# A change to a kernel

A Trainium2 kernel in Tile. Each change is traced through the code before it is run; then its result is given, and at the end why.

## The inputs

From the reference program:

~~~python
kernel_name = 'mk_prb_d2_jaxref_r8_78e25d'
~~~

The reference program's inputs, by name, type and shape:

~~~text
L0_attn_x: float32 [8, 256, 256]
L0_attn_Wq: float32 [256, 256]
L0_attn_Wk: float32 [256, 256]
L0_attn_Wv: float32 [256, 256]
L0_attn_Wo: float32 [256, 256]
L0_ffn_gate_w: float32 [8, 256]
L0_ffn_shared_wg: float32 [352, 256]
L0_ffn_shared_wu: float32 [352, 256]
L0_ffn_shared_wd: float32 [256, 352]
L0_ffn_exp_wg: float32 [8, 176, 256]
L0_ffn_exp_wu: float32 [8, 176, 256]
L0_ffn_exp_wd: float32 [8, 256, 176]
L1_attn_W_d_q: float32 [85, 256]
L1_attn_b_d_q: float32 [85]
L1_attn_q_norm_g: float32 [85]
L1_attn_q_norm_b: float32 [85]
L1_attn_W_u_q: float32 [256, 85]
L1_attn_b_u_q: float32 [256]
L1_attn_W_d_kv: float32 [136, 256]
L1_attn_b_d_kv: float32 [136]
L1_attn_kv_norm_g: float32 [128]
L1_attn_kv_norm_b: float32 [128]
L1_attn_W_u_kv: float32 [384, 128]
L1_attn_b_u_kv: float32 [384]
L1_attn_W_o: float32 [256, 256]
L1_attn_b_o: float32 [256]
L1_ffn_gate_W_packed: int32 [2048, 128]
L1_ffn_gate_scales: float32 [2048, 8]
L1_ffn_up_W_packed: int32 [2048, 128]
L1_ffn_up_scales: float32 [2048, 8]
L1_ffn_down_W_packed: int32 [256, 1024]
L1_ffn_down_scales: float32 [256, 64]
~~~

## The kernel

This version passes the check below.

~~~python
from contextlib import ExitStack
import numpy as np
import concourse.bass as bass
import concourse.tile as tile
from concourse import mybir
from concourse._compat import with_exitstack
F32 = mybir.dt.float32
F32R = mybir.dt.float32r
F16 = mybir.dt.float16
BF16 = mybir.dt.bfloat16
I32 = mybir.dt.int32
U8 = mybir.dt.uint8
FP8E5 = mybir.dt.float8e5
AF = mybir.ActivationFunctionType
ALU = mybir.AluOpType
AX = mybir.AxisListType
PSUM = bass.MemoryType.PSUM
DRAM = bass.MemoryType.DRAM
NT = 16
NB = 4
NE = 8
NSLOT = 39
EPS = 1e-5
def _emit(main, sides):
    st = [[g, n, t0, t1, 0, True] for g, n, t0, t1 in sides]
    p = 0.0
    for c in main:
        p += c
        for e in st:
            while e[5] and p >= e[2] and e[4] < e[1] * min(1.0, (p - e[2]) / (e[3] - e[2])):
                e[4] += 1
                e[5] = next(e[0], None) is not None
    for e in st:
        for _ in e[0]:
            pass
def _chain(*gens):
    for g in gens:
        yield from g
S2, S1 = 18, 13
@with_exitstack
def tile_model(ctx: ExitStack, tc: tile.TileContext, a: dict, out: bass.AP):
    nc = tc.nc
    keep = ctx.enter_context(tc.tile_pool(name="keep", bufs=1))
    work = ctx.enter_context(tc.tile_pool(name="work", bufs=2))
    psum = ctx.enter_context(tc.tile_pool(name="psum", bufs=2, space=PSUM))
    dram = ctx.enter_context(tc.tile_pool(name="dram", bufs=1, space=DRAM))
    def f(ap):
        return ap.bitcast(F32)
    def s2(name, shape=(128, 512), dt=F32):
        return work.tile(list(shape), dt, name=name, tag="s2", bufs=S2)
    def s1(name, shape=(128, 256), dt=F32):
        return work.tile(list(shape), dt, name=name, tag="s1", bufs=S1)
    def s0(name, shape, dt):
        return work.tile(list(shape), dt, name=name, tag="s0", bufs=8)
    def bank(tag, shape=(128, 512)):
        return psum.tile(list(shape), F32, name="ps" + tag, tag=tag, bufs={"A": 3, "G": 3, "Y": 2}[tag])
    def load(pool, name, dtype=F32, tag=None):
        t = pool.tile(list(a[name].shape), dtype, name=name, tag=tag or name)
        nc.sync.dma_start(out=t, in_=a[name])
        return t
    def mm3(ps, lhs, rhs, start, stop):
        nc.tensor.matmul(ps, lhsT=lhs[0], rhs=rhs[0], start=start, stop=False)
        nc.tensor.matmul(ps, lhsT=lhs[0], rhs=rhs[1], start=False, stop=False)
        nc.tensor.matmul(ps, lhsT=lhs[1], rhs=rhs[0], start=False, stop=stop)
    def split(hi, lo, src, lo_eng, hi_eng=None):
        if hi_eng is nc.vector:
            nc.vector.tensor_copy(hi, src)
        else:
            nc.scalar.copy(hi, src)
        if lo_eng is nc.gpsimd:
            nc.gpsimd.tensor_tensor(lo, src, f(hi), ALU.subtract)
        else:
            nc.vector.tensor_tensor(lo, src, f(hi), ALU.subtract)
    def center(dst, src):
        st = work.tile([128, 6], F32, name="st", tag="st", bufs=4)
        nc.vector.bn_stats(st, src)
        mv = work.tile([128, 2], F32, name="mv", tag="mv", bufs=4)
        nc.vector.bn_aggr(mv, st)
        rs = work.tile([128, 2], F32, name="rs", tag="rs", bufs=4)
        nc.gpsimd.tensor_scalar(rs[:, 0:1], mv[:, 1:2], EPS, None, ALU.add)
        nc.gpsimd.tensor_tensor(rs[:, 1:2], rs[:, 0:1], neghalf, ALU.pow)
        nc.vector.tensor_scalar(dst, src, mv[:, 0:1], rs[:, 1:2], ALU.subtract, ALU.mult)
    x_res = keep.tile([128, NT, 256], F32, name="x_res")
    xv = a["x"].rearrange("(t p) h -> p t h", p=128)
    outv = out.rearrange("(t p) h -> p t h", p=128)
    for i in range(2):
        nc.sync.dma_start(out=x_res[:, 2 * i : 2 * i + 2, :], in_=xv[:, 2 * i : 2 * i + 2, :])
    ident = load(keep, "ident")
    neghalf = keep.tile([128, 1], F32, name="neghalf")
    nc.gpsimd.memset(neghalf, -0.5)
    w12 = keep.tile([128, 2, NT], F32, name="w12")
    slot = keep.tile([128, 2, NT], I32, name="slot")
    tok = keep.tile([128, NSLOT], I32, name="tok")
    eidx = keep.tile([1, NSLOT], I32, name="eidx")
    xn_d = dram.tile([2048, 256], F32, name="xn_d")
    ys_d = dram.tile([NSLOT * 128, 256], F32, name="ys_d")
    wgu_d = dram.tile([2, 2, 128, 2, 1024], F32, name="wgu_d")
    wd_d = dram.tile([8, 128, 2, 2, 256], F32, name="wd_d")
    dq_d = dram.tile([NB, 96, 16, 512], BF16, name="dq_d")
    dk_d = dram.tile([NB, 96, 16, 512], BF16, name="dk_d")
    big = ctx.enter_context(tc.tile_pool(name="big", bufs=1))
    def region(tag, shape, dt=F32R, bufs=1):
        return big.tile(list(shape), dt, name="r" + tag, tag=tag, bufs=bufs)
    def xT_tile(tag):
        return region(tag, [128, 2, 2, 512], bufs=2)
    early = ExitStack()
    rt = early.enter_context(tc.tile_pool(name="rt", bufs=1, side="right"))
    wr1 = region("R1", [128, 4352])
    gu = [wr1[:, 1408 * x : 1408 * x + 1408].rearrange("p (k m) -> p k m", k=2) for x in range(2)]
    sd = [wr1[:, 2816 + 768 * x : 2816 + 768 * x + 768].rearrange("p (c h) -> p c h", c=3) for x in range(2)]
    gw = rt.tile([128, 2, 2, 8], F32R, name="gw")
    rw_raw = s1("raw", (128, 2, 8))
    nc.sync.dma_start(out=rw_raw, in_=a["w_rt"])
    split(gw[:, :, 0, :], gw[:, :, 1, :], rw_raw, nc.vector)
    graw = {}
    for c in range(2):
        for k in range(2):
            raw = s2("raw", (128, 352))
            nc.sync.dma_start(out=raw, in_=a["w_shgu"][:, k, 352 * c : 352 * c + 352])
            graw[k, c] = raw
    def shared_gu_split(c):
        for k in range(2):
            split(gu[0][:, k, 352 * c : 352 * c + 352], gu[1][:, k, 352 * c : 352 * c + 352], graw[k, c], nc.vector if c == 0 else nc.gpsimd)
    for b in range(1, NB):
        nc.sync.dma_start(out=x_res[:, 4 * b : 4 * b + 4, :], in_=xv[:, 4 * b : 4 * b + 4, :])
    def shared_down_weights():
        for c in range(3):
            raw = s1("raw")
            nc.sync.dma_start(out=raw, in_=a["w_shd"][:, c])
            split(sd[0][:, c], sd[1][:, c], raw, nc.gpsimd)
            yield 1
    revi = load(rt, "revi")
    first0 = load(rt, "first0")
    ut = load(rt, "ut", F16)
    iot = load(rt, "iot", F16)
    jio = load(rt, "jio", F16)
    ids = load(rt, "ids")
    jrow = load(rt, "jrow")
    ones = rt.tile([128, NE], F32, name="ones")
    nc.vector.memset(ones, 1.0)
    onesh = rt.tile([128, 128], F16, name="onesh")
    nc.vector.memset(onesh, 1.0)
    lg = rt.tile([128, NT, NE], F32, name="lg")
    eg = [region(f"G{x}", [128, 5632]) for x in range(2)]
    egv = [e.rearrange("p (e k m) -> p e k m", e=NE, k=2) for e in eg]
    ed = [region(f"D{x}", [128, 4096]) for x in range(2)]
    edv = [e.rearrange("p (e k m) -> p e k m", e=NE, k=2) for e in ed]
    def routed_weights():
        for e in range(NE):
            for k in range(2):
                raw = s2("raw", (128, 352))
                nc.sync.dma_start(out=raw, in_=a["w_egu"][:, e, k])
                split(egv[0][:, e, k], egv[1][:, e, k], raw, nc.gpsimd)
                yield 0.3
            raw = s2("raw", (88, 2, 256))
            nc.sync.dma_start(out=raw, in_=a["w_ed"][:, e])
            split(edv[0][:88, e], edv[1][:88, e], raw, nc.gpsimd)
            yield 0.3
    xT = {}
    def norm_block(b, first):
        x_ = xT_tile("XA" if not first or b < 2 else "XB")
        xT[(first, b)] = (x_[:, 0], x_[:, 1])
        tps = [bank("A"), bank("A")]
        for i in range(4):
            t = 4 * b + i
            xn = s1("xn")
            center(xn, x_res[:, t, :])
            if first:
                nc.sync.dma_start(out=xn_d[128 * t : 128 * t + 128, :], in_=xn)
            for k in range(2):
                src = xn[:, 128 * k : 128 * k + 128]
                if not first:
                    src = xn.rearrange("p (h two) -> p two h", two=2)[:, k, :]
                nc.tensor.transpose(tps[k][:, 128 * i : 128 * i + 128], src, ident)
            yield 0.22
        for k in range(2):
            split(x_[:, 0, k, :], x_[:, 1, k, :], tps[k], nc.vector)
        if first:
            yield 0.0
            lp = bank("A")
            for k in range(2):
                nc.tensor.matmul(lp[:16], lhsT=gw[:, k].rearrange("p x e -> p (x e)"), rhs=x_[:, 0, k, :], start=k == 0, stop=False)
                nc.tensor.matmul(lp[:8], lhsT=gw[:, k, 0, :], rhs=x_[:, 1, k, :], start=False, stop=k == 1)
            l16 = s2("l16", (16, 512))
            nc.scalar.copy(l16, lp[:16])
            yield 0.86
            lt = bank("A", (128, 4, 2, 8))
            for i in range(4):
                nc.tensor.transpose(lt[:, i].rearrange("p x e -> p (x e)"), l16[:, 128 * i : 128 * i + 128], ident[:16, :16])
            lo8 = s1("lo8", (128, 4, 8))
            nc.vector.tensor_copy(lo8, lt[:, :, 1, :])
            nc.vector.tensor_tensor(lg[:, 4 * b : 4 * b + 4, :], lt[:, :, 0, :], lo8, ALU.add)
            yield 0.2
    def proj(ps, w, c0, m, xt):
        for k in range(2):
            mm3(ps[:m], (w[0][:, k, c0 : c0 + m], w[1][:, k, c0 : c0 + m]), (xt[0][:, k, :], xt[1][:, k, :]), k == 0, k == 1)
    hT = {}
    def shared_up(b):
        xt = xT[(True, b)]
        hT[b] = []
        for c in range(3):
            m = 96 if c == 2 else 128
            g = bank("G")
            proj(g, gu, 128 * c, m, xt)
            sg = s2("sg")
            nc.scalar.activation(sg[:m], g[:m], AF.Silu)
            yield 1.3
            u = bank("G")
            proj(u, gu, 352 + 128 * c, m, xt)
            nc.vector.tensor_tensor(sg[:m], sg[:m], u[:m], ALU.mult)
            hh, hl = s2("hh", dt=F32R), s2("hl", dt=F32R)
            split(hh[:m], hl[:m], sg[:m], nc.gpsimd)
            hT[b].append((hh, hl))
            yield 1.3
    def shared_down(b):
        for i in range(4):
            sl = slice(128 * i, 128 * i + 128)
            yp = bank("Y")
            for c in range(3):
                m = 96 if c == 2 else 128
                mm3(yp[:, :256], [h[:m, sl] for h in hT[b][c]], [w[:m, c] for w in sd], c == 0, c == 2)
            t = 4 * b + i
            nc.vector.tensor_tensor(x_res[:, t, :], x_res[:, t, :], yp[:, :256], ALU.add)
            yield 1.0
    def routing():
        shp = [128, NT, NE]
        def T(name, dt=F32, s=shp):
            return rt.tile(s, dt, name=name)
        revb = revi.unsqueeze(1).to_broadcast(shp)
        ex = T("ex")
        nc.scalar.activation(ex, lg, AF.Exp, scale=-1.0)
        nc.vector.tensor_scalar(ex, ex, 1.0, None, ALU.add)
        sc = T("sc")
        nc.vector.reciprocal(sc, ex)
        yield 0.4
        ms, ohs = [], []
        cur = sc
        for k in range(2):
            m = T(f"m{k}", s=[128, NT])
            nc.vector.tensor_reduce(m, cur, AX.X, ALU.max)
            eq = rt.tile(shp, F32, name="eq", tag="tmp", bufs=2)
            nc.vector.tensor_tensor(eq, cur, m.unsqueeze(2).to_broadcast(shp), ALU.is_equal)
            yield 0.4
            nc.vector.tensor_tensor(eq, eq, revb, ALU.mult)
            r1 = T(f"r1{k}", s=[128, NT])
            nc.vector.tensor_reduce(r1, eq, AX.X, ALU.max)
            yield 0.4
            oh = T(f"oh{k}")
            nc.vector.tensor_tensor(oh, r1.unsqueeze(2).to_broadcast(shp), revb, ALU.is_equal)
            if k == 0:
                cur = T("s2")
                nc.vector.scalar_tensor_tensor(cur, oh, -2.0, sc, ALU.mult, ALU.add)
            ms.append(m)
            ohs.append(oh)
            yield 0.4
        pick = T("pick", F16)
        nc.vector.tensor_tensor(pick, ohs[0], ohs[1], ALU.add)
        pickf = pick.rearrange("p i e -> p (i e)")
        rank = bank("A", (128, NT, NE))
        nc.tensor.matmul(rank.rearrange("p i e -> p (i e)"), lhsT=ut, rhs=pickf, start=True, stop=True)
        cntp = bank("A", (128, NT, NE))
        nc.tensor.matmul(cntp.rearrange("p i e -> p (i e)"), lhsT=onesh, rhs=pickf, start=True, stop=True)
        wsum = T("wsum", s=[128, NT])
        nc.vector.tensor_tensor(wsum, ms[0], ms[1], ALU.add)
        nc.vector.tensor_scalar(wsum, wsum, 1e-20, None, ALU.add)
        rw = T("rw", s=[128, NT])
        nc.vector.reciprocal(rw, wsum)
        for k in range(2):
            nc.vector.scalar_tensor_tensor(w12[:, k, :], ms[k], 2.5, rw, ALU.mult, ALU.mult)
        yield 0.4
        cnt = T("cnt", s=[128, NE, NT])
        nc.vector.tensor_copy(cnt, cntp.rearrange("p i e -> p e i"))
        inc = T("inc", s=[128, NE, NT])
        nc.vector.tensor_tensor_scan(
            inc.rearrange("p e i -> p (e i)"), first0, cnt.rearrange("p e i -> p (e i)"), 0.0, ALU.mult, ALU.add
        )
        yield 0.4
        exc = T("exc", s=[128, NE, NT])
        nc.vector.tensor_tensor(exc, inc, cnt, ALU.subtract)
        nti = T("nti", I32, [128, NE])
        nc.vector.tensor_scalar(nti, inc[:, :, NT - 1], 127.0, None, ALU.add)
        nc.vector.tensor_scalar(nti, nti, 7, None, ALU.logical_shift_right)
        ntf = T("ntf", s=[128, NE])
        nc.vector.tensor_copy(ntf, nti)
        yield 0.4
        cum = T("cum", s=[128, NE])
        nc.vector.tensor_tensor_scan(cum, ones, ntf, 0.0, ALU.mult, ALU.add)
        base = T("base", s=[128, NE])
        nc.vector.tensor_tensor(base, cum, ntf, ALU.subtract)
        nc.vector.scalar_tensor_tensor(
            exc, base.unsqueeze(2).to_broadcast([128, NE, NT]), 128.0, exc, ALU.mult, ALU.add
        )
        yield 0.4
        pos = T("pos")
        nc.vector.tensor_tensor(pos, rank, exc.rearrange("p e i -> p i e"), ALU.add)
        slf = T("slf", s=[128, 2, NT])
        for k in range(2):
            pk = rt.tile(shp, F32, name="pk", tag="tmp", bufs=2)
            nc.vector.tensor_tensor(pk, pos, ohs[k], ALU.mult)
            nc.vector.tensor_reduce(slf[:, k, :], pk, AX.X, ALU.add)
            yield 0.4
        nc.vector.tensor_copy(slot, slf)
        rmi = T("rmi", I32, [128, 2, NT])
        nc.vector.tensor_scalar(rmi, slot, 127, None, ALU.bitwise_and)
        sji = T("sji", I32, [128, 2, NT])
        nc.vector.tensor_scalar(sji, slot, 7, None, ALU.logical_shift_right)
        rm = T("rm", F32, [128, 2, NT])
        nc.vector.tensor_copy(rm, rmi)
        sj = T("sj", F32, [128, 2, NT])
        nc.vector.tensor_copy(sj, sji)
        yield 0.4
        le = s2("le", (1, NSLOT, NE))
        nc.vector.tensor_tensor(
            le, cum[0:1].unsqueeze(1).to_broadcast([1, NSLOT, NE]),
            jrow[0:1].unsqueeze(2).to_broadcast([1, NSLOT, NE]), ALU.is_le,
        )
        ef = rt.tile([1, NSLOT], F32, name="ef")
        nc.vector.tensor_reduce(ef, le, AX.X, ALU.add)
        nc.vector.tensor_scalar(eidx, ef, float(NE - 1), None, ALU.min)
        yield 0.4
        tokp = bank("A", (128, NSLOT))
        for k in range(2):
            for i in range(NT):
                mo = rt.tile([128, 128], F16, name="mo", tag="mo", bufs=4)
                nc.vector.tensor_scalar(mo, iot, rm[:, k, i : i + 1], None, ALU.is_equal)
                no = rt.tile([128, NSLOT], F16, name="no", tag="no", bufs=4)
                nc.vector.tensor_scalar(no, jio, sj[:, k, i : i + 1], ids[:, i : i + 1], ALU.is_equal, ALU.mult)
                nc.tensor.matmul(tokp, lhsT=mo, rhs=no, start=k == 0 and i == 0, stop=k == 1 and i == NT - 1)
                yield 0.2
        nc.vector.tensor_copy(tok, tokp)
        yield 0.1
    def dequant(pname, sname, i, dst, direct=False):
        pk = s2("pk", dt=I32)
        nc.sync.dma_start(out=pk, in_=a[pname][:, i])
        sb = s2("sb")
        nc.sync.dma_start(out=sb, in_=a[sname][:, i])
        p8 = s0("p8", (128, 512), U8)
        nc.vector.tensor_copy(p8, pk.bitcast(U8).rearrange("p (n b) -> p n b", b=4)[:, :, 0])
        p32 = p8.bitcast(I32)
        yield 0.3
        for par in range(2):
            c1 = s0("c1", (128, 128), I32)
            c2 = s0("c2", (128, 128), I32)
            if par == 0:
                nc.vector.tensor_scalar(c1, p32, 1, 0x0E0E0E0E, ALU.logical_shift_left, ALU.bitwise_and)
                nc.vector.tensor_scalar(c2, p32, 4, -0x7F7F7F80, ALU.logical_shift_left, ALU.bitwise_and)
            else:
                nc.vector.tensor_scalar(c1, p32, 3, 0x0E0E0E0E, ALU.logical_shift_right, ALU.bitwise_and)
                nc.vector.tensor_scalar(c2, p32, -0x7F7F7F80, None, ALU.bitwise_and)
            nc.vector.tensor_tensor(c1, c1, c2, ALU.bitwise_or)
            w = s2("wdq")
            nc.vector.scalar_tensor_tensor(w, c1.bitcast(FP8E5), 16384.0, sb, ALU.mult, ALU.mult)
            yield 0.5
            if direct:
                split(dst(0, par), dst(1, par), w, nc.gpsimd)
                yield 0.5
                continue
            wh, wl = s2("wh", dt=F32R), s2("wl", dt=F32R)
            split(wh, wl, w, nc.gpsimd)
            for x, t in ((0, wh), (1, wl)):
                d, tv = dst(x, par), f(t)
                if len(d.shape) == 3:
                    tv = tv.rearrange("p (c h) -> p c h", h=256)
                nc.sync.dma_start(out=d, in_=tv)
            yield 0.5
    def dequant_d(i):
        return dequant(
            "down_p", "down_s", i, lambda x, par: wd_d[2 * i : 2 * i + 2, :, x, par, :].rearrange("c p h -> p c h")
        )
    def dequant_gu(m, i):
        n = ("gate", "up")[m]
        if i < 2:
            return dequant(n + "_p", n + "_s", i, lambda x, par: wgu_d[m, x, :, par, 512 * i : 512 * i + 512])
        return dequant(
            n + "_p", n + "_s", i, lambda x, par: wgu[m][x][:, par, 512 * i : 512 * i + 512], True
        )
    def moe():
        st = {}
        def gather(j):
            xg = s1("xg")
            nc.gpsimd.indirect_dma_start(
                out=xg, out_offset=None, in_=xn_d[:, :],
                in_offset=bass.IndirectOffsetOnAxis(ap=tok[:, j : j + 1], axis=0),
            )
            st[j] = {"xg": xg}
        def xpose(j):
            tp = bank("A", (128, 256))
            for k in range(2):
                nc.tensor.transpose(tp[:, 128 * k : 128 * k + 128], st[j]["xg"][:, 128 * k : 128 * k + 128], ident)
            gh, gl = s1("gh", dt=F32R), s1("gl", dt=F32R)
            split(gh, gl, tp, nc.vector)
            st[j]["g"] = (gh, gl)
        def up(j):
            ev = nc.tensor.value_load(eidx[0:1, j : j + 1], min_val=0, max_val=NE - 1)
            st[j]["ev"] = ev
            gp = bank("G", (128, 352))
            for k in range(2):
                mm3(
                    gp, [g[:, 128 * k : 128 * k + 128] for g in st[j]["g"]],
                    [w[:, bass.ds(ev, 1), k, :] for w in egv], k == 0, k == 1,
                )
            h = s1("h", (128, 176))
            nc.scalar.activation(h, gp[:, 0:176], AF.Silu)
            nc.vector.tensor_tensor(h, h, gp[:, 176:352], ALU.mult)
            st[j]["h"] = h
        def hpose(j):
            hp = bank("A", (128, 256))
            for k in range(2):
                nc.tensor.transpose(hp[:88, 128 * k : 128 * k + 128], st[j]["h"][:, 88 * k : 88 * k + 88], ident)
            hh, hl = s1("hh", dt=F32R), s1("hl", dt=F32R)
            split(hh[:88], hl[:88], hp[:88], nc.vector)
            st[j]["hT"] = (hh, hl)
        def down(j):
            ev = st[j]["ev"]
            yp = bank("Y", (128, 256))
            for k in range(2):
                mm3(
                    yp, [h[:88, 128 * k : 128 * k + 128] for h in st[j]["hT"]],
                    [w[:88, bass.ds(ev, 1), k, :] for w in edv], k == 0, k == 1,
                )
            ys = s1("ys")
            nc.scalar.copy(ys, yp)
            nc.sync.dma_start(out=ys_d[128 * j : 128 * j + 128, :], in_=ys)
            del st[j]
        for j in range(3):
            gather(j)
        xpose(0)
        for j in range(NSLOT + 1):
            if j < NSLOT:
                up(j)
                yield 0.95
            if j + 3 < NSLOT:
                gather(j + 3)
            if j + 1 < NSLOT:
                xpose(j + 1)
            if j > 0:
                down(j - 1)
            yield 0.86
            if j < NSLOT:
                hpose(j)
            yield 0.22
    def attn_weights():
        w = region("R1", [128, 4096])
        at = [w[:, 2048 * x : 2048 * x + 2048].rearrange("p (m k e) -> p m k e", m=4, k=2) for x in range(2)]
        for m in range(4):
            raw = s2("raw", (128, 2, 256))
            nc.sync.dma_start(out=raw, in_=a["w_att"][:, m])
            split(at[0][:, m], at[1][:, m], raw, nc.gpsimd)
        return at
    def combine(t):
        for k in range(2):
            yg = s1("yg")
            nc.gpsimd.indirect_dma_start(
                out=yg, out_offset=None, in_=ys_d[:, :],
                in_offset=bass.IndirectOffsetOnAxis(ap=slot[:, k, t : t + 1], axis=0),
            )
            nc.vector.scalar_tensor_tensor(
                x_res[:, t, :], yg, w12[:, k, t : t + 1], x_res[:, t, :], ALU.mult, ALU.add
            )
    def lin_attn(at, one):
        vT = {}
        def out_proj(b):
            for i in range(4):
                sl = slice(128 * i, 128 * i + 128)
                yp = bank("Y", (128, 256))
                for ec in range(2):
                    mm3(yp, [v[:, sl] for v in vT[b][ec]], [w[:, 3, ec, :] for w in at], ec == 0, ec == 1)
                t = 4 * b + i
                nc.vector.tensor_tensor(x_res[:, t, :], x_res[:, t, :], yp, ALU.add)
                yield 0.65
        for b in range(NB):
            vT[b] = []
            for ec in range(2):
                combine(4 * b + 2 * ec)
                ps = [None] * 3
                for m in (1, 2, 0):
                    ps[m] = bank("G")
                    proj(ps[m], [w[:, m] for w in at], 128 * ec, 128, xT[(True, b)])
                    if m == 1:
                        kv = s2("kv")
                        nc.scalar.copy(kv, ps[1])
                    elif m == 2:
                        nc.vector.tensor_tensor(kv, kv, ps[2], ALU.mult)
                        cs = s2("cs")
                        for s in range(2):
                            sl = slice(256 * s, 256 * s + 256)
                            nc.vector.tensor_tensor_scan(cs[:, sl], one.to_broadcast([128, 256]), kv[:, sl], 0.0, ALU.mult, ALU.add)
                    else:
                        nc.vector.scalar_tensor_tensor(cs, cs, 0.0625, ps[0], ALU.mult, ALU.mult)
                        vh, vl = s2("vh", dt=F32R), s2("vl", dt=F32R)
                        split(vh, vl, cs, nc.gpsimd)
                        vT[b].append((vh, vl))
                    yield 1.3
                combine(4 * b + 2 * ec + 1)
                if ec == 0 and b > 0:
                    yield from out_proj(b - 1)
        yield from out_proj(NB - 1)
    for _ in norm_block(0, True):
        pass
    shared_gu_split(0)
    shared_gu_split(1)
    _emit(
        _chain(
            shared_up(0), shared_up(1), shared_down(0), shared_up(2), shared_down(1),
            shared_up(3), shared_down(2), shared_down(3),
        ),
        [
            (_chain(*[norm_block(b, True) for b in range(1, NB)]), 21, 0.5, 9.0),
            (shared_down_weights(), 3, 6.0, 12.0),
            (routing(), 49, 10.0, 36.0),
            (routed_weights(), 24, 4.0, 46.0),
        ],
    )
    early.close()
    at = attn_weights()
    one = keep.tile([128, 1], F32, name="one")
    nc.gpsimd.memset(one, 1.0)
    _emit(moe(), [(_chain(*[dequant_gu(m, i) for i in range(2) for m in range(2)], dequant_d(0)), 25, 2.0, 76.0)])
    late = ctx.enter_context(tc.tile_pool(name="late", bufs=1, side="right"))
    v_aug = late.tile([128, 4, 16, 32], F32, name="v_aug")
    nc.gpsimd.memset(v_aug, 0.0)
    nc.gpsimd.memset(v_aug[:, :, :, 16:17], 1.0)
    wgu = []
    wdc = []
    def ffn_weights():
        for m, tg in ((0, "G"), (1, "D")):
            pair = []
            for x in range(2):
                t = region(f"{tg}{x}", [128, 5632 if m == 0 else 4096])
                v = t[:, 0:4096].rearrange("p (k n) -> p k n", k=2)
                nc.sync.dma_start(out=f(v[:, :, 0:1024]), in_=wgu_d[m, x])
                pair.append(v)
                if m == 0:
                    wdc.append(t[:, 4096:5120].rearrange("p (x q h) -> p x q h", x=2, q=2))
            wgu.append(pair)
    done = [0] * NT
    def finish(t):
        done[t] += 1
        if done[t] == 2:
            nc.sync.dma_start(out=outv[:, t, :], in_=x_res[:, t, :])
    def ffn():
        pend = []
        yps = {}
        def down(b, ci, ih, il):
            w = wdc[(ci // 2) % 2]
            for i in range(4):
                sl = slice(128 * i, 128 * i + 128)
                o = yps[b][i // 2][:, i % 2, :]
                r = [w[:, x, ci % 2, :] for x in range(2)]
                nc.tensor.matmul(o, lhsT=ih[:, sl], rhs=r[0], start=ci == 0 and i % 2 == 0, stop=False)
                nc.tensor.matmul(o, lhsT=ih[:, sl], rhs=r[1], start=False, stop=False)
                nc.tensor.matmul(o, lhsT=il[:, sl], rhs=r[0], start=False, stop=ci == 15 and i % 2 == 1)
                yield 0.33
            if ci == 15:
                for i in range(4):
                    t = 4 * b + i
                    nc.vector.tensor_tensor(x_res[:, t, :], x_res[:, t, :], yps[b][i // 2][:, i % 2, :], ALU.add)
                    finish(t)
        for b in range(NB):
            xt = xT[(False, b)]
            for ci in range(16):
                if ci == 2:
                    yps[b] = [bank("Y", (128, 2, 256)) for _ in range(2)]
                if ci % 2 == 0:
                    nc.sync.dma_start(out=f(wdc[(ci // 2) % 2]), in_=wd_d[ci // 2])
                g = bank("G")
                for k in range(2):
                    cs = slice(128 * ci, 128 * ci + 128)
                    mm3(g, [w[:, k, cs] for w in wgu[0]], (xt[0][:, k, :], xt[1][:, k, :]), k == 0, k == 1)
                    yield 0.65
                gc, g2 = s2("gc"), s2("g2")
                nc.scalar.copy(gc, g)
                nc.scalar.activation(g2, g, AF.Square)
                nc.vector.scalar_tensor_tensor(g2, g2, 1.0 / 0.044715, gc, ALU.add, ALU.mult)
                nc.scalar.activation(g2, g2, AF.Tanh, scale=0.7978845608028654 * 0.044715)
                u = bank("G")
                for k in range(2):
                    mm3(u, [w[:, k, cs] for w in wgu[1]], (xt[0][:, k, :], xt[1][:, k, :]), k == 0, k == 1)
                    yield 0.65
                nc.vector.scalar_tensor_tensor(g2, g2, 1.0, gc, ALU.add, ALU.mult)
                nc.vector.scalar_tensor_tensor(gc, g2, 0.5, u, ALU.mult, ALU.mult)
                ih, il = s2("ih", dt=F32R), s2("il", dt=F32R)
                split(ih, il, gc, nc.gpsimd)
                pend.append((b, ci, ih, il))
                if len(pend) > 2:
                    yield from down(*pend.pop(0))
        for p in pend:
            yield from down(*p)
    lw = {}
    def attn1_weights():
        w = region("R1", [128, 3328])
        wdn = [w[:, 512 * x : 512 * x + 512].rearrange("p (k m) -> p k m", k=2) for x in range(2)]
        wuk = [w[:, 1024 + 384 * x : 1024 + 384 * x + 384] for x in range(2)]
        wo1 = [w[:, 1792 + 512 * x : 1792 + 512 * x + 512].rearrange("p (k m) -> p k m", k=2) for x in range(2)]
        wq = w[:85, 2816:3328].rearrange("p (x c m) -> p x c m", x=2, c=2)
        for name, ws in (("w_dn", wdn), ("w_ukv", wuk), ("w_o1", wo1)):
            sh = list(a[name].shape)
            raw = s2("raw", [sh[0], sh[1] * sh[2]])
            rv = raw.rearrange("p (k m) -> p k m", k=sh[1]) if sh[1] > 1 else raw
            nc.sync.dma_start(out=rv, in_=a[name] if sh[1] > 1 else a[name][:, 0])
            split(ws[0], ws[1], rv, nc.gpsimd)
        for n in ("bdn", "bvo", "lnp", "bqk", "csb", "cmask"):
            lw[n] = load(late, n)
        uq, csw = s2("uq", (85, 3, 128)), s2("csw", (85, 3, 128))
        nc.sync.dma_start(out=uq, in_=a["w_uq"])
        nc.sync.dma_start(out=csw, in_=a["csw"])
        nc.vector.tensor_tensor(uq, uq, csw, ALU.mult)
        nc.vector.tensor_tensor(uq[:, 1, :], uq[:, 1, :], uq[:, 2, :], ALU.add)
        split(wq[:, 0], wq[:, 1], uq[:, 0:2, :], nc.gpsimd)
        bq4 = late.tile([128, 2], F32, name="bq4")
        bqk, csb = lw["bqk"], lw["csb"]
        nc.vector.tensor_scalar(bq4[:, 0:1], bqk[:, 0:1], 0.25, None, ALU.mult)
        nc.vector.tensor_scalar(bq4[:, 1:2], bqk[:, 1:2], csb[:, 0:1], None, ALU.mult)
        nc.vector.scalar_tensor_tensor(bq4[:, 1:2], bqk[:, 2:3], csb[:, 1:2], bq4[:, 1:2], ALU.mult, ALU.add)
        lw.update(wdn=wdn, wuk=wuk, wo1=wo1, wuq=[wq[:, x] for x in range(2)], bq4=bq4)
        lw["aug"] = []
        for i in range(2):
            ag = region("XB", [128, 2, 8, 256], BF16, bufs=2)
            nc.vector.memset(ag[96:98, 1], 1.0)
            lw["aug"].append(ag)
    def split3(src, p):
        pcs = [s1(f"pc{i}", (128, 512), BF16) for i in range(3)]
        r = s2("r3")
        nc.vector.tensor_copy(pcs[0][:p], src)
        nc.vector.tensor_tensor(r[:p], src, pcs[0][:p], ALU.subtract)
        nc.scalar.copy(pcs[1][:p], r[:p])
        nc.gpsimd.tensor_tensor(pcs[2][:p], r[:p], pcs[1][:p], ALU.subtract)
        return pcs
    QS = ((0, 1, 2), (3, 4), (5,))
    KS = ((0, 3, 5), (1, 4), (2,))
    kvl = {}
    def latents(b):
        xt = xT[(False, b)]
        wdn, wuk, wuq = lw["wdn"], lw["wuk"], lw["wuq"]
        tq, tk = None, None
        cns = []
        def tr(i):
            sl = slice(128 * i, 128 * i + 128)
            nc.tensor.transpose(tq[:104, sl], cns[i][:, 0:104], ident)
            nc.tensor.transpose(tk[:, sl], cns[i][:, 128:256], ident)
        tq, tk = bank("A"), bank("A")
        for i in range(4):
            ps = bank("A", (128, 256))
            sl = slice(128 * i, 128 * i + 128)
            for k in range(2):
                mm3(ps, [x[:, k, sl] for x in xt], [w[:, k, :] for w in wdn], k == 0, k == 1)
            c = s1("c")
            nc.vector.tensor_tensor(c, ps, lw["bdn"], ALU.add)
            cn = s1("cn")
            nc.gpsimd.memset(cn[:, 85:96], 0.0)
            center(cn[:, 0:85], c[:, 0:85])
            center(cn[:, 128:256], c[:, 96:224])
            nc.vector.tensor_copy(cn[:, 96:104], c[:, 224:232])
            cns.append(cn)
            yield 0.65
            if i > 0:
                tr(i - 1)
                yield 0.22
        yield 0.0
        tr(3)
        krT = s2("krT", (8, 512))
        nc.vector.tensor_copy(krT, tq[96:104, :])
        lat = []
        lnp = lw["lnp"]
        for j, (p, src) in enumerate(((85, tq), (128, tk))):
            cl = s2("cl")
            nc.scalar.activation(cl[:p], src[:p], AF.Identity, scale=lnp[:p, 2 * j : 2 * j + 1], bias=lnp[:p, 2 * j + 1 : 2 * j + 2])
            ch, c2 = s2("ch", dt=F32R), s2("c2", dt=F32R)
            split(ch[:p], c2[:p], cl[:p], nc.vector)
            lat.append((ch[:p], c2[:p]))
        yield 0.22
        def send(dst, pcs, slots, half, bc):
            for pc, ss in zip(pcs, slots):
                for s0 in ss:
                    d = dst[b, 16 * s0 + half : 16 * s0 + half + 8]
                    if bc:
                        nc.sync.dma_start(out=d, in_=pc[:8].unsqueeze(1).to_broadcast([8, 16, 512]))
                    else:
                        nc.sync.dma_start(out=d.rearrange("d h t -> (d h) t"), in_=pc)
        send(dk_d, split3(krT, 8), KS, 8, True)
        for w, l, bias, dst, sl, half in (
            ([w[:, 0, :] for w in wuq], lat[0], lw["bq4"][:, 0:1], dq_d, QS, 0),
            ([w[:, 1, :] for w in wuq], lat[0], lw["bq4"][:, 1:2], dq_d, QS, 8),
            ([w[:, 0:128] for w in wuk], lat[1], lw["bqk"][:, 3:4], dk_d, KS, 0),
        ):
            ps = bank("A")
            mm3(ps, w, l, True, True)
            qa = s2("qa")
            nc.scalar.activation(qa, ps, AF.Identity, bias=bias)
            send(dst, split3(qa, 128), sl, half, False)
            yield 0.65
        kvl[b] = lat[1]
    def values(q):
        b = q // 2
        for i in range(2):
            ps = bank("A", (128, 256))
            o = 256 * (q % 2) + 128 * i
            mm3(ps, [x[:, o : o + 128] for x in kvl[b]], [w[:, 128:384] for w in lw["wuk"]], True, True)
            nc.vector.tensor_tensor(
                v_aug[:, 2 * (q % 2) + i, :, 0:16], ps.rearrange("p (h d) -> p h d", d=16),
                lw["bvo"][:, 0].rearrange("p (h d) -> p h d", d=16), ALU.add,
            )
            yield 1
    yT = {}
    def scores_max(n):
        b, s, hf = n // 4, n // 2 % 2, n % 2
        cmask = lw["cmask"]
        qg, kg = lw["aug"][n % 2][:, 0], lw["aug"][n % 2][:, 1]
        hs = slice(8 * hf, 8 * hf + 8)
        ts = slice(256 * s, 256 * s + 256)
        nc.sync.dma_start(out=qg[0:96], in_=dq_d[b, :, hs, ts])
        nc.sync.dma_start(out=kg[0:96], in_=dk_d[b, :, hs, ts])
        mq = work.tile([128, 2, 8], F32, name="mq", tag="mq", bufs=2)
        for _ in range(3):
            yield 1
        for qt in (1, 0):
            nk = 256 if qt else 128
            per = 512 // nk
            for h0 in range(0, 8, per):
                ps = bank("A")
                for h in range(h0, h0 + per):
                    nc.tensor.matmul(
                        ps[:, (h - h0) * nk : (h - h0 + 1) * nk],
                        lhsT=qg[0:96, h, 128 * qt : 128 * qt + 128], rhs=kg[0:96, h, 0:nk], start=True, stop=True,
                    )
                for h in range(h0, h0 + per):
                    junk = s0("junk", (128, 256), BF16)
                    nc.vector.tensor_tensor_reduce(
                        junk[:, :nk], ps[:, (h - h0) * nk : (h - h0 + 1) * nk], cmask[:, 256 - nk :],
                        1.0, -1e30, ALU.add, ALU.max, mq[:, qt, h : h + 1],
                    )
                yield 1
        yield 1
        mt = bank("A", (128, 256))
        for qt in range(2):
            nc.tensor.transpose(mt[:8, 128 * qt : 128 * qt + 128], mq[:, qt, :], ident)
        nmh, nml = s0("nmh", (8, 256), BF16), s0("nml", (8, 256), BF16)
        nc.scalar.activation(nmh, mt[:8], AF.Copy, scale=-1.0)
        nc.vector.scalar_tensor_tensor(nml, mt[:8], -1.0, nmh, ALU.mult, ALU.subtract)
        nc.sync.dma_start(out=qg[96:97], in_=nmh)
        nc.sync.dma_start(out=qg[97:98], in_=nml)
        yield 1
    def probs_values(n):
        b, s, hf = n // 4, n // 2 % 2, n % 2
        qg, kg = lw["aug"][n % 2][:, 0], lw["aug"][n % 2][:, 1]
        ysb = {}
        def keep_causal(p, m):
            nc.gpsimd.affine_select(p, p, [[0, m], [1, 128]], ALU.is_ge, 0.0, base=0, channel_multiplier=-1)
        def pv(g, pts, p1):
            o = bank("A", (128, 256))
            for x in range(4):
                h = 8 * hf + 4 * g + x
                nc.tensor.matmul(o[32 * x : 32 * x + 32, :], lhsT=v_aug[:, 2 * s, h, :], rhs=pts[x // 2][:, x % 2, :], start=True, stop=False)
            for x in range(4):
                h = 8 * hf + 4 * g + x
                nc.tensor.matmul(o[32 * x : 32 * x + 32, 128:256], lhsT=v_aug[:, 2 * s + 1, h, :], rhs=p1[:, x, :], start=False, stop=True)
            ysb[g] = s1("ysb")
            nc.scalar.copy(ysb[g], o)
        pend = None
        for g in range(2):
            pts = []
            for hp in range(2):
                ps = bank("A")
                for x in range(2):
                    h = 4 * g + 2 * hp + x
                    nc.tensor.matmul(ps[:, 256 * x : 256 * x + 256], lhsT=kg[0:98, h, 0:128], rhs=qg[0:98, h, :], start=True, stop=True)
                pt = s2("pt", (128, 2, 256))
                nc.scalar.activation(pt.rearrange("p x q -> p (x q)"), ps, AF.Exp)
                keep_causal(pt[:, :, 0:128], 2)
                pts.append(pt)
                yield 1
            ps = bank("A")
            for x in range(4):
                h = 4 * g + x
                nc.tensor.matmul(ps[:, 128 * x : 128 * x + 128], lhsT=kg[0:98, h, 128:256], rhs=qg[0:98, h, 128:256], start=True, stop=True)
            p1 = s2("p1", (128, 4, 128))
            nc.scalar.activation(p1.rearrange("p x q -> p (x q)"), ps, AF.Exp)
            keep_causal(p1, 4)
            yield 1
            if pend:
                pv(*pend)
                yield 1
            pend = (g, pts, p1)
        yield 1
        pv(*pend)
        yield 1
        yns = []
        for qt in range(2):
            yt = bank("A", (128, 256))
            for g in range(2):
                nc.tensor.transpose(yt[:, 128 * g : 128 * g + 128], ysb[g][:, 128 * qt : 128 * qt + 128], ident)
            ytv = yt.rearrange("p (h c) -> p h c", c=32)
            rz = work.tile([128, 8], F32, name="rz", tag="rz", bufs=2)
            nc.vector.reciprocal(rz, ytv[:, :, 16])
            yn = s0("yn", (128, 128), F32)
            nc.vector.tensor_tensor(
                yn.rearrange("p (h d) -> p h d", d=16), ytv[:, :, 0:16],
                rz.unsqueeze(2).to_broadcast([128, 8, 16]), ALU.mult,
            )
            yns.append(yn)
            yield 1
        tp = bank("A", (128, 256))
        for qt in range(2):
            nc.tensor.transpose(tp[:, 128 * qt : 128 * qt + 128], yns[qt], ident)
        yh, yl = s1("yh", dt=F32R), s1("yl", dt=F32R)
        split(yh, yl, tp, nc.vector)
        yT[n] = (yh, yl)
        yield 1
        if hf == 1:
            yield 1
            for qt in range(2):
                po = bank("A", (128, 256))
                sl = slice(128 * qt, 128 * qt + 128)
                for k in range(2):
                    mm3(po, [y[:, sl] for y in yT[n - 1 + k]], [w[:, k, :] for w in lw["wo1"]], k == 0, k == 1)
                t = 4 * b + 2 * s + qt
                nc.vector.tensor_tensor(x_res[:, t, :], x_res[:, t, :], po, ALU.add)
                nc.gpsimd.tensor_tensor(x_res[:, t, :], x_res[:, t, :], lw["bvo"][:, 1], ALU.add)
                finish(t)
                yield 1
    for _ in lin_attn(at, one):
        pass
    ffn_weights()
    for _ in norm_block(0, False):
        pass
    attn1_weights()
    CH = 3.92
    sides = []
    def side(g, n, t0, t1):
        sides.append((t0, (g, n, CH * t0, CH * t1)))
    side(latents(0), 14, 0.2, 4.0)
    for n in range(16):
        o = 3.4 * n
        side(scores_max(n), 12, 4.5 + o, 7.4 + o)
        side(probs_values(n), 15 if n % 2 else 12, 8.2 + o, 11.2 + o)
    for q in range(8):
        side(values(q), 2, 6.8 * q + 1.4 + 3.0, 6.8 * q + 7.0)
    for b in range(1, NB):
        side(norm_block(b, False), 5, 13.6 * b - 6.0, 13.6 * b - 2.0)
        side(latents(b), 14, 13.6 * b - 2.0, 13.6 * b + 3.6)
    side(dequant_d(1), 5, 0.2, 2.5)
    side(_chain(dequant_gu(0, 2), dequant_gu(1, 2)), 10, 2.5, 7.0)
    side(dequant_d(2), 5, 5.0, 7.0)
    side(_chain(dequant_gu(0, 3), dequant_gu(1, 3)), 10, 7.0, 11.0)
    side(dequant_d(3), 5, 9.0, 11.0)
    _emit(ffn(), [s for _, s in sorted(sides, key=lambda z: z[0])])
def layout(i):
    f4 = np.float32
    o = {}
    g = {k: np.asarray(v) for k, v in i.items()}
    o["x"] = g["L0_attn_x"].reshape(2048, 256)
    def kp(wt):
        return wt.reshape(2, 128, -1).transpose(1, 0, 2)
    o["w_shgu"] = kp(np.concatenate([g["L0_ffn_shared_wg"].T, g["L0_ffn_shared_wu"].T], 1))
    o["w_rt"] = kp(g["L0_ffn_gate_w"].T)
    sd = np.zeros((384, 256), f4)
    sd[:352] = g["L0_ffn_shared_wd"].T
    o["w_shd"] = sd.reshape(3, 128, 256).transpose(1, 0, 2)
    o["w_att"] = np.stack([kp(g["L0_attn_" + n].T) for n in ("Wq", "Wk", "Wv", "Wo")], 1)
    egu = np.concatenate([g["L0_ffn_exp_wg"], g["L0_ffn_exp_wu"]], 1)
    o["w_egu"] = egu.transpose(2, 0, 1).reshape(2, 128, 8, 352).transpose(1, 2, 0, 3)
    o["w_ed"] = g["L0_ffn_exp_wd"].transpose(2, 0, 1).reshape(2, 88, 8, 256).transpose(1, 2, 0, 3)
    o["ident"] = np.eye(128, dtype=f4)
    o["revi"] = np.broadcast_to(8 - np.arange(8, dtype=f4), (128, 8))
    fi = np.ones((128, 8, 16), f4)
    fi[:, :, 0] = 0
    o["first0"] = fi.reshape(128, 128)
    o["ut"] = np.triu(np.ones((128, 128)), 1).astype(np.float16)
    o["iot"] = np.broadcast_to(np.arange(128), (128, 128)).astype(np.float16)
    o["jio"] = np.broadcast_to(np.arange(NSLOT), (128, NSLOT)).astype(np.float16)
    o["ids"] = (np.arange(16)[None, :] * 128 + np.arange(128)[:, None]).astype(f4)
    o["jrow"] = np.arange(NSLOT, dtype=f4)[None, :]
    def kr(wt):
        return wt.reshape(128, 2, -1)
    wq, wkv = g["L1_attn_W_d_q"].T, g["L1_attn_W_d_kv"].T
    z = np.zeros
    o["w_dn"] = kr(np.concatenate([wq, z((256, 11), f4), wkv, z((256, 24), f4)], 1))
    bd = np.concatenate([g["L1_attn_b_d_q"], z(11, f4), g["L1_attn_b_d_kv"], z(24, f4)])
    o["bdn"] = np.broadcast_to(bd, (128, 256))
    uq = g["L1_attn_W_u_q"].reshape(16, 16, 85)
    bq = g["L1_attn_b_u_q"].reshape(16, 16)
    sw = (np.arange(8) + 4) % 8 + 8
    sel = [np.arange(8), np.arange(8, 16), sw]
    o["w_uq"] = np.stack([uq[:, d].transpose(2, 1, 0).reshape(85, 128) for d in sel], 1)
    ukv = g["L1_attn_W_u_kv"].reshape(16, 24, 128)
    bkv = g["L1_attn_b_u_kv"].reshape(16, 24)
    o["w_ukv"] = np.concatenate(
        [ukv[:, :8].transpose(2, 1, 0).reshape(128, 128), ukv[:, 8:].reshape(256, 128).T], 1
    )[:, None, :]
    o["w_o1"] = kp(g["L1_attn_W_o"].T)
    o["bqk"] = np.stack([bq[:, d].T.reshape(128) for d in sel] + [bkv[:, :8].T.reshape(128)], 1)
    o["bvo"] = np.broadcast_to(np.stack([bkv[:, 8:].reshape(256), g["L1_attn_b_o"]]), (128, 2, 256))
    lnp = z((128, 4), f4)
    lnp[:85, 0] = g["L1_attn_q_norm_g"]
    lnp[:85, 1] = g["L1_attn_q_norm_b"]
    lnp[:, 2] = g["L1_attn_kv_norm_g"]
    lnp[:, 3] = g["L1_attn_kv_norm_b"]
    o["lnp"] = lnp
    inv = (f4(1.0) / f4(10000.0)) ** (np.arange(0, 8, 2, dtype=f4) / f4(8))
    fr = np.arange(16, dtype=f4)[:, None] * inv[None, :]
    cos, sin = np.cos(fr).astype(f4) * f4(0.25), np.sin(fr).astype(f4) * f4(0.25)
    c8 = np.concatenate([cos, cos], 1).T.reshape(128)
    s8 = np.concatenate([sin, -sin], 1).T.reshape(128)
    o["csb"] = np.stack([c8, s8], 1)
    o["csw"] = np.broadcast_to(np.stack([np.full(128, 0.25, f4), c8, s8]), (85, 3, 128))
    m = z((128, 256), f4)
    m[:, 128:] = np.where(np.arange(128)[None, :] > np.arange(128)[:, None], f4(-1e30), f4(0))
    o["cmask"] = m
    for n in ("gate", "up"):
        p = g[f"L1_ffn_{n}_W_packed"].reshape(8, 128, 2, 128)
        o[n + "_p"] = p.transpose(3, 0, 2, 1).reshape(128, 4, 512)
        sc = g[f"L1_ffn_{n}_scales"].reshape(8, 128, 2, 8)
        o[n + "_s"] = np.repeat(sc.transpose(3, 0, 2, 1).reshape(8, 4, 512), 16, 0)
    o["down_p"] = g["L1_ffn_down_W_packed"].T.reshape(8, 128, 256).transpose(1, 0, 2).reshape(128, 4, 512)
    o["down_s"] = np.repeat(
        g["L1_ffn_down_scales"].T.reshape(8, 8, 256).transpose(1, 0, 2).reshape(8, 4, 512), 16, 0
    )
    return {k: np.ascontiguousarray(v) for k, v in o.items()}
def kernel(**inputs):
    import concourse.bacc as _bacc
    import concourse.tile as _tile
    from concourse.bass_utils import run_bass_kernel_spmd as _run
    nc = _bacc.Bacc("TRN2", target_bir_lowering=False, num_devices=1)
    lay = layout(inputs)
    arrays, aps = {}, {}
    for name, arr in lay.items():
        arrays[f"in_{name}"] = arr
        aps[name] = nc.dram_tensor(f"in_{name}", arr.shape, mybir.dt.from_np(arr.dtype), kind="ExternalInput").ap()
    out = nc.dram_tensor("out_0", (2048, 256), F32, kind="ExternalOutput").ap()
    with _tile.TileContext(nc) as tc:
        tile_model(tc, aps, out)
    r = _run(nc, [arrays], core_ids=[0])
    return r.results[0]["out_0"].reshape(8, 256, 256)
~~~

## The check

Each version is built for the chip and then run in the instruction-level simulator with its race detector on. The run must end, and the outputs must be finite and agree with the reference within bounds. A version can fail by a data race, a semaphore race, a deadlock, NaN or inf, wrong values, a read of memory that it has not written, or a refusal by the build. The simulator fills memory that was never written with NaN and refuses most reads of bytes that still belong to an earlier tile. Tile gives a tile its slot at its first write; tiles of one tag take their slots in the order in which the code first writes them, while other ready work may be reordered; a deadlock over slots is found when the kernel is built.

## Change 1, to the kernel above

~~~diff
--- before.py
+++ after.py
@@ -21,15 +21,23 @@
 NE = 8
 NSLOT = 39
 EPS = 1e-5
+LAG = 1.0
 def _emit(main, sides):
     st = [[g, n, t0, t1, 0, True] for g, n, t0, t1 in sides]
     p = 0.0
+    def due(e):
+        return e[2] + (e[3] - e[2]) * (e[4] + 0.5) / e[1]
     for c in main:
         p += c
-        for e in st:
-            while e[5] and p >= e[2] and e[4] < e[1] * min(1.0, (p - e[2]) / (e[3] - e[2])):
-                e[4] += 1
-                e[5] = next(e[0], None) is not None
+        lag = 0.0
+        while True:
+            ready = [e for e in st if e[5] and due(e) <= p - lag]
+            if not ready:
+                break
+            e = min(ready, key=due)
+            e[4] += 1
+            e[5] = next(e[0], None) is not None
+            lag = LAG
     for e in st:
         for _ in e[0]:
             pass
@@ -160,19 +168,25 @@
     def norm_block(b, first):
         x_ = xT_tile("XA" if not first or b < 2 else "XB")
         xT[(first, b)] = (x_[:, 0], x_[:, 1])
-        tps = [bank("A"), bank("A")]
+        xns = []
         for i in range(4):
             t = 4 * b + i
             xn = s1("xn")
             center(xn, x_res[:, t, :])
             if first:
                 nc.sync.dma_start(out=xn_d[128 * t : 128 * t + 128, :], in_=xn)
-            for k in range(2):
-                src = xn[:, 128 * k : 128 * k + 128]
+            xns.append(xn)
+            yield 0.0
+        yield 0.0
+        tps = []
+        for k in range(2):
+            tps.append(bank("A"))
+            for i in range(4):
+                src = xns[i][:, 128 * k : 128 * k + 128]
                 if not first:
-                    src = xn.rearrange("p (h two) -> p two h", two=2)[:, k, :]
+                    src = xns[i].rearrange("p (h two) -> p two h", two=2)[:, k, :]
                 nc.tensor.transpose(tps[k][:, 128 * i : 128 * i + 128], src, ident)
-            yield 0.22
+        yield 0.88
         for k in range(2):
             split(x_[:, 0, k, :], x_[:, 1, k, :], tps[k], nc.vector)
         if first:
@@ -632,13 +646,7 @@
     def latents(b):
         xt = xT[(False, b)]
         wdn, wuk, wuq = lw["wdn"], lw["wuk"], lw["wuq"]
-        tq, tk = None, None
         cns = []
-        def tr(i):
-            sl = slice(128 * i, 128 * i + 128)
-            nc.tensor.transpose(tq[:104, sl], cns[i][:, 0:104], ident)
-            nc.tensor.transpose(tk[:, sl], cns[i][:, 128:256], ident)
-        tq, tk = bank("A"), bank("A")
         for i in range(4):
             ps = bank("A", (128, 256))
             sl = slice(128 * i, 128 * i + 128)
@@ -646,18 +654,23 @@
                 mm3(ps, [x[:, k, sl] for x in xt], [w[:, k, :] for w in wdn], k == 0, k == 1)
             c = s1("c")
             nc.vector.tensor_tensor(c, ps, lw["bdn"], ALU.add)
+            yield 0.65
             cn = s1("cn")
             nc.gpsimd.memset(cn[:, 85:96], 0.0)
             center(cn[:, 0:85], c[:, 0:85])
             center(cn[:, 128:256], c[:, 96:224])
             nc.vector.tensor_copy(cn[:, 96:104], c[:, 224:232])
             cns.append(cn)
-            yield 0.65
-            if i > 0:
-                tr(i - 1)
-                yield 0.22
+            yield 0.0
         yield 0.0
-        tr(3)
+        tq = bank("A")
+        for i in range(4):
+            nc.tensor.transpose(tq[:104, 128 * i : 128 * i + 128], cns[i][:, 0:104], ident)
+        yield 0.44
+        tk = bank("A")
+        for i in range(4):
+            nc.tensor.transpose(tk[:, 128 * i : 128 * i + 128], cns[i][:, 128:256], ident)
+        yield 0.44
         krT = s2("krT", (8, 512))
         nc.vector.tensor_copy(krT, tq[96:104, :])
         lat = []
~~~

### Trace

1. The hunks, in order.
 - `_emit`: a `due` time per side step. One ready step is taken at `due <= p`, the rest of the round at `due <= p - 1.0`, always the smallest `due` first. The old cap at `e[1]` steps is gone.
 - `norm_block`: four `center` calls with a yield each, one extra yield, then bank "A" twice with eight transposes, then `yield 0.88`. Touches tag s1, PSUM tag A, `x_` (XA/XB).
 - `latents`, first hunk: `tr` and the early pair of A banks are removed.
 - `latents`, second hunk: yields move, and `tq` and `tk` are allocated after the loop, one after the other.
 - The call sites with their step counts and windows, such as `21, 0.5, 9.0`, are not altered.

2. Step counts against the unchanged windows. With `first` true, the new `norm_block` yields four times in the loop, then 0.0, 0.88, 0.0, 0.86 and 0.2, nine in all; the old one yielded 4+1+1+1 = 7. Three chained blocks give 27 steps, while the call site still says 21. Does the surplus stall until the drain? No: `due` has no cap, and the yielded 0.0 is not None, so `e[5]` stays true. Step k (from 0) has due 0.5 + 8.5(k+0.5)/21, so the steps run on to k=26 at 0.5 + 8.5·26.5/21 = 11.23, past the window's end of 9.0.

3. What each step writes. Block 3 holds k=18 to 26: 18-21 are the centers, 22 is empty, 23 the transposes, 24 the split into `x_`, 25 the logits matmuls and `l16`, 26 the line `nc.vector.tensor_tensor(lg[:, 4 * b : 4 * b + 4, :], ...)`. So `lg[:, 12:16, :]` is written by the call with due 11.23. No other line writes `lg`; it has no memset.

4. Who reads `lg`? `routing()`, first call: `nc.scalar.activation(ex, lg, AF.Exp, scale=-1.0)`, over all 16 tiles. Its entry is `49, 10.0, 36.0`, so its first due is 10 + 26·0.5/49 = 10.265. That is smaller than 11.23. Does the lag or another rule hold it back? The rounds have to be run.

5. Rounds of the first `_emit`; the main stream adds 1.3 each. N = norm step, R = routed_weights (due 4.875 + 1.75 per step), D = shared_down_weights (7, 9, 11).
 - p=1.3: N0 (0.70). Next bound 0.3: none.
 - p=2.6: N1 (1.11), then N2 (1.51).
 - p=3.9: N3, N4, N5 (2.73).
 - p=5.2: N6 (3.13), N7, N8 (3.94).
 - p=6.5: N9 (4.35), N10, R0 (4.875), N11 (5.15).
 - p=7.8: N12 (5.56), N13, N14, R1 (6.625), N15 (6.77).
 - p=9.1: D0 (7.0), N16, N17, N18 (7.99).
 - p=10.4: R2 (8.375), N19, N20, D1 (9.0), N21 (9.20); the bound 9.4 stops the rest.
 - p=11.7: N22 (9.61); bound 10.7 then admits N23 (10.01), R3 (10.125), routing step 0 (10.265), N24 (10.42). N25 (10.82) and N26 (11.23) exceed it.
 So routing's `Exp` is emitted while N24, N25 and N26 have not been.

6. Does Tile's ordering rescue this? Dependencies come from the traced order of accesses: the `Exp` is traced before the block 3 write of `lg`, so that pair becomes a write after read and the write waits for the read. The `Exp` therefore reads `lg[:, 12:16, :]`, 4·8·4 = 128 bytes per partition, with no earlier writer under that tile. In the earlier version 21 steps ended by p=9.1 and routing began past 10, so the order was by windows alone; nothing in the code ties the two generators together.

7. Other orders in that first `_emit`. Does `shared_up(1)`, which starts after p=7.8, find its `x_`? N6 is the split of block 1, emitted at p=5.2, so yes. `shared_up(2)` starts at 19.6, after N15 at p=7.8. `shared_down(0)` starts at 15.6; D2 is due at 11 and is taken by p=13.0 at the latest. These close.

8. PSUM tag A, three slots. `norm_block` allocates two banks within one call and splits them in the next; between the calls another side may ask for one A bank. Slots go in written order, and each bank is evacuated by instructions emitted later that need only banks already held or freed. In `latents`, `tq` is read through the later `krT` copy and the `activation`, while `tk` is the next bank. A third-party `ps` takes the remaining slot, and a fourth request would need one of the three released. Whether such a meeting occurs in the last phase depends on counts not fully run here.

9. The last phase has the same pattern. `norm_block(b, False)` now yields 6 times, with its split in the seventh call; `side(..., 5, 13.6 * b - 6.0, 13.6 * b - 2.0)` gives that call due −6 + 4·6.5/5 = −0.8 relative to 13.6b. `latents(b)` has first due −2 + 5.6·0.5/14 = −1.8. Its first call runs `mm3(ps, [x[:, k, sl] for x in xt], ...)` on the `x_` of block b. So for b=1 to 3 the matmul can be traced before any write of that tile, one more unwritten read. Against this, `latents` itself now has 15 yields for n=14; its last send is due at 13.6b+3.8 and `scores_max` begins at 13.6b+4.62, so that pair keeps its order.

10. Weighing. The read of step 5 is fixed by the emission arithmetic, with no dependence on hardware timing, and is met early, before the routing result exists. No build rule printed here forbids it, since `lg` already has writers for tiles 0 to 11. The simulator holds NaN in bytes never written; the pool `rt` is the first on the right side, so no earlier tile owns them. The failure is expected as a read of memory never written; it may also be reported as NaN out of the `Exp`. Step 9 is a second case of the same kind, later. The forecast is G, with E the nearest alternative.

Verdict before the run: it reads memory that it has not written, or goes out of bounds (chance of passing: 3 in 100).

### Result

The version read memory that it had not written, or went out of bounds.

~~~text
RuntimeError: Attempt to read data for sbuf tensor lg_124 (id: 29) accessed memory that's partially uninitialized
~~~

## Trying a fix

Steps 2 to 6 found it: the partly uninitialized `lg_124` is `lg`, which routing's `Exp` reads before block 3's logits. The first count is to match the new yields: 27 here. Step 9's slip takes 7 for the second `norm_block` and 16 for `latents`, including the `kvl` call.

~~~diff
--- before.py
+++ after.py
@@ -520,5 +520,5 @@
         ),
         [
-            (_chain(*[norm_block(b, True) for b in range(1, NB)]), 21, 0.5, 9.0),
+            (_chain(*[norm_block(b, True) for b in range(1, NB)]), 27, 0.5, 9.0),
             (shared_down_weights(), 3, 6.0, 12.0),
             (routing(), 49, 10.0, 36.0),
@@ -842,5 +842,5 @@
     def side(g, n, t0, t1):
         sides.append((t0, (g, n, CH * t0, CH * t1)))
-    side(latents(0), 14, 0.2, 4.0)
+    side(latents(0), 16, 0.2, 4.0)
     for n in range(16):
         o = 3.4 * n
@@ -850,6 +850,6 @@
         side(values(q), 2, 6.8 * q + 1.4 + 3.0, 6.8 * q + 7.0)
     for b in range(1, NB):
-        side(norm_block(b, False), 5, 13.6 * b - 6.0, 13.6 * b - 2.0)
-        side(latents(b), 14, 13.6 * b - 2.0, 13.6 * b + 3.6)
+        side(norm_block(b, False), 7, 13.6 * b - 6.0, 13.6 * b - 2.0)
+        side(latents(b), 16, 13.6 * b - 2.0, 13.6 * b + 3.6)
     side(dequant_d(1), 5, 0.2, 2.5)
     side(_chain(dequant_gu(0, 2), dequant_gu(1, 2)), 10, 2.5, 7.0)
~~~

The last `lg` write is now due at 8.84, before routing's 10.265. Each later split is due at 13.6b-2.29, before `latents` at 13.6b-1.83. The remaining risk is slots: `tq` and `tk`, or the two `tps`, leave one A bank for calls that free theirs at once. Tag s1 stays below 13. A hidden slot cycle is possible but unlikely. Chance of passing: 88 in 100.

The patched version passed the check.

The run confirms that the four counts together pass; the patched version was not run on a chip. It cures the fault: the last `lg` write is traced before its reader. No line of the change is given up, though the added yields sit closer together in the old windows. Moving routing's start past 11.23 would mend `lg` too. The counts of 7 and 16 were not tested alone, so they are not proven separately. By recount, step 9's slip needs only the 7: with `latents(b)` left at 14 its first call is due at 13.6b-1.8, already after the split at 13.6b-2.29. The 16 only matches the count to the calls.

## Why change 1 failed

The rule comes from the code: only trace order ties `lg`'s writer to its reader, and `_emit` sets that order by windows and counts. Before the change, 21 calls covered 21 yields and ended before routing's window opened. On a chip (not run) the same program would read leftover SBUF bytes as logits for four tiles and likely route those tokens wrongly; the fault lies in the program.

The trace in hindsight. The forecast was right, and steps 2 to 5 decided it: the nine yields, the dues and the rounds recount correctly. Step 8 left the PSUM slot question open; a deadlock over slots is found when the kernel is built, and this version was built and failed only in the simulator, so it had none, nor had the patched version. Step 9's second fault, which the failing run did not reach, is mended by recount in the patched version, where each split of `norm_block(b, False)` falls due before the first call of `latents(b)`.

To carry over. When a change adds yields to a generator that an emitter paces by a hand-written step count, recount the yields, compute the due of the last write, and compare it with the due of the first call that reads that buffer in every other generator, or with the point where the main stream reads it.
